# A change to a kernel

A Trainium2 kernel in raw Bass. Each change is traced through the code before it is run; then its result is given, and at the end why.

## The inputs

The reference program's inputs, by name, type and shape:

~~~text
x: float32 [4, 256, 128]
ctx_512: float32 [4, 1601, 64]
L0_attn_Wq: float32 [128, 256]
L0_attn_Wk: float32 [128, 256]
L0_attn_Wv: float32 [128, 256]
L0_attn_Wo: float32 [256, 128]
L0_xattn_Wk: float32 [128, 128]
L0_xattn_bk: float32 [128]
L0_xattn_Wq: float32 [128, 128]
L0_xattn_bq: float32 [128]
L0_xattn_Wv: float32 [128, 128]
L0_xattn_bv: float32 [128]
L0_xattn_Wck: float32 [64, 128]
L0_xattn_bck: float32 [128]
L0_xattn_Wcq: float32 [128, 128]
L0_xattn_bcq: float32 [128]
L0_xattn_Wcv: float32 [64, 128]
L0_xattn_bcv: float32 [128]
L0_xattn_Wp: float32 [128, 128]
L0_xattn_bp: float32 [128]
L0_ffn_gate_W: float32 [8, 128]
L0_ffn_W_gate: float32 [8, 512, 128]
L0_ffn_W_up: float32 [8, 512, 128]
L0_ffn_W_down: float32 [8, 128, 512]
L1_attn_w_qkv: float32 [3072, 128]
L1_attn_w_fproj: float32 [64, 32]
L1_attn_b_fproj: float32 [64]
L1_attn_w_out: float32 [128, 1024]
L1_attn_b_out: float32 [128]
L1_xattn_ln1_g: float32 [128]
L1_xattn_ln1_b: float32 [128]
L1_xattn_ln2_g: float32 [128]
L1_xattn_ln2_b: float32 [128]
L1_xattn_a1_wq: float32 [16, 128, 32]
L1_xattn_a1_wk: float32 [16, 128, 32]
L1_xattn_a1_wv: float32 [16, 128, 32]
L1_xattn_a1_li1_w: float32 [512, 128]
L1_xattn_a1_li1_b: float32 [128]
L1_xattn_a1_lnx_g: float32 [128]
L1_xattn_a1_lnx_b: float32 [128]
L1_xattn_a1_lny_g: float32 [128]
L1_xattn_a1_lny_b: float32 [128]
L1_xattn_a1_ln3_g: float32 [128]
L1_xattn_a1_ln3_b: float32 [128]
L1_xattn_a1_li2_w: float32 [128, 512]
L1_xattn_a1_li2_b: float32 [512]
L1_xattn_a1_li3_w: float32 [512, 128]
L1_xattn_a1_li3_b: float32 [128]
L1_xattn_a2_wq: float32 [16, 128, 32]
L1_xattn_a2_wk: float32 [16, 64, 32]
L1_xattn_a2_wv: float32 [16, 64, 32]
L1_xattn_a2_li1_w: float32 [512, 128]
L1_xattn_a2_li1_b: float32 [128]
L1_xattn_a2_lnx_g: float32 [128]
L1_xattn_a2_lnx_b: float32 [128]
L1_xattn_a2_lny_g: float32 [64]
L1_xattn_a2_lny_b: float32 [64]
L1_xattn_a2_ln3_g: float32 [128]
L1_xattn_a2_ln3_b: float32 [128]
L1_xattn_a2_li2_w: float32 [128, 512]
L1_xattn_a2_li2_b: float32 [512]
L1_xattn_a2_li3_w: float32 [512, 128]
L1_xattn_a2_li3_b: float32 [128]
L1_ffn_centroids: float32 [8, 128]
L1_ffn_ln_g: float32 [8, 128]
L1_ffn_ln_b: float32 [8, 128]
L1_ffn_w1: float32 [8, 512, 128]
L1_ffn_b1: float32 [8, 512]
L1_ffn_w2: float32 [8, 128, 512]
L1_ffn_b2: float32 [8, 128]
~~~

## The kernel

This version passes the check below. Parts that the changes do not touch are left out, as marked.

~~~python
from contextlib import ExitStack
import numpy as np
import concourse.bass as bass
from concourse import mybir
F32 = mybir.dt.float32
BF16 = mybir.dt.bfloat16
ALU = mybir.AluOpType
ACT = mybir.ActivationFunctionType
AX = mybir.AxisListType
P = 128
B = 4
N = 256
C = 128
CC = 64
T_CTX = 1601
# ... lines 16 to 18 left out
H = 16
BH = B * H
E = 8
F = 512
FB = F // P
# ... lines 24 to 29 stand in the diff
K_PART = {1: (0, 1, 2, 0, 1, 0), 2: (0, 1, 0, 1, 2, 0)}
class Sem:
    def __init__(self, ctx, nc, name):
        self.s = ctx.enter_context(nc.semaphore(name))
        self.base = CREDIT
    def at(self, n):
        return n + self.base
    def passed(self, n):
        self.base += n
class K:
    def __init__(self):
        self.sems = {}
def columns(widths):
    at, n = {}, 0
    for name, w in widths:
        at[name] = (n, w)
# ... lines 46 to 71 left out
def stage_setup(nc, k, ctx, d):
    def sb(name, shape, dt=F32):
        return ctx.enter_context(nc.sbuf_tensor(name, shape, dt))
    k.ps = ctx.enter_context(nc.psum_tensor("ps", [P, 8, 512], F32))
# ... lines 76 to 78 left out
    k.identb = sb("identb", [P, P], BF16)
    k.mask_qk = sb("mask_qk", [P, P], BF16)
# ... lines 81 to 86 stand in the diff
    k.ln_st = sb("ln_st", [P, NT, 6])
    k.ln_mv = sb("ln_mv", [P, NT, 2])
    k.ln_lg = sb("ln_lg", [P, NT])
    k.ln_rs = sb("ln_rs", [P, NT])
    for name in ("loaded", "filled", "mm", "read", "read2", "mm2", "st1", "st2", "act", "act2", "pool", "vec",
                 "scores", "scores_read", "negmax", "shift_t", "shift_in", "st_ready", "exp_done",
                 "probs_used", "out_read", "masked", "ops0", "ops1", "ops2", "ops3", "weights0", "weights1",
                 "wrote0", "wrote1", "wrote2", "wrote3", "vwrote0", "vwrote1", "vwrote2", "vwrote3", "values0", "values1", "divided", "inverted", "out"):
        k.sems[name] = Sem(ctx, nc, name)
    sems = k.sems
    with nc.Block() as block:
        @block.sync
        def _(sp):
            for s in sems.values():
                sp.sem_inc(s.s, CREDIT)
            sp.dma_start(k.col[:, :], d["col"]).then_inc(sems["loaded"].s, 16)
            sp.dma_start(k.row[:, :], d["row"].broadcast_to([P, ROW_N])).then_inc(sems["loaded"].s, 16)
            sp.dma_start(k.x[:, :, :], d["x"].rearrange("(t p) c -> p t c", p=P)).then_inc(sems["loaded"].s, 16)
    with nc.Block() as block:
        @block.sync
        def _(sp):
            sp.wait_ge(sems["loaded"].s, sems["loaded"].at(48))
        @block.gpsimd
        def _(g):
            f = sems["filled"]
            g.memset(k.ident[:, :], 0.0).then_inc(f.s, 1)
            g.memset(k.mask_qk[:, :], 0.0).then_inc(f.s, 1)
            g.memset(k.mask_kq[:, :], 0.0).then_inc(f.s, 1)
# ... lines 115 to 121 stand in the diff
                            base=0, pattern=[[-1, P]], channel_multiplier=1).then_inc(f.s, 1)
            g.affine_select(out=k.mask_kq[:, :], in_=k.mask_kq[:, :], compare_op=ALU.is_ge, fill=NEG,
# ... lines 124 to 134 stand in the diff
    with nc.Block() as block:
        @block.vector
        def _(v):
# ... lines 138 to 150 left out
            if gain is not None:
# ... lines 152 to 154 left out
                v.tensor_tensor(dst[:, :, :], dst[:, :, :], g3, ALU.mult).then_inc(vec.s, 1)
                v.wait_ge(vec.s, vec.at(4))
                v.tensor_tensor(dst[:, :, :], dst[:, :, :], b3, ALU.add).then_inc(vec.s, 1)
# ... lines 158 to 163 stand in the diff
            a.activation(k.ln_rs[:, :], k.ln_lg[:, :], ACT.Exp, scale=-0.5).then_inc(act.s, 1)
    vec.passed(nv[0])
    act.passed(2)
def stage_transpose(nc, k, src, outs):
    mm, read = k.sems["mm"], k.sems["read"]
# ... lines 169 to 187 left out
def stage_load(nc, k, moves):
    loaded = k.sems["loaded"]
    with nc.Block() as block:
        @block.sync
        def _(sp):
            for dst, src in moves:
                sp.dma_start(dst, src).then_inc(loaded.s, 16)
# ... lines 195 to 211 stand in the diff
                if p == m0 and (mn == 1 or rep):
                    self.moves[-1] = (mp, ms, mn + 1, m0, True)
                    continue
                if p == m0 + mn and not rep:
# ... lines 216 to 225 stand in the diff
        self.DP = max(D, 32)
        self.G = P // self.DP
        self.NB = H // self.G
        self.ap = nc.dram_tensor(name, (B * self.NB, T, P), F32, kind="Internal").ap()
    def store(self, sp, sem, b, t0, n, tile):
        sp.dma_start(self.ap[bass.ds(b * self.NB, self.NB), t0:t0 + n, :].rearrange("k t c -> t k c"),
                     tile[0:n, :].rearrange("p (k c) -> p k c", c=P)).then_inc(sem.s, 16)
RING = 4
LAG = 2
def stage_project(nc, k, name, heads, values):
    mm, read, act, vec, pool = (k.sems[n] for n in ("mm", "read", "act", "vec", "pool"))
    wrote = [k.sems["wrote%d" % n] for n in range(RING)]
    vwrote = [k.sems["vwrote%d" % n] for n in range(RING)]
    units = [(item, c) for item in heads for c in range(2)]
    U = len(units)
    NV = NT if values else 0
    stored = [0] * RING
# ... lines 243 to 249 stand in the diff
    with ExitStack() as ctx:
        full = ctx.enter_context(nc.sbuf_tensor(name + "_full", [P, RING, 512], F32))
        rest = ctx.enter_context(nc.sbuf_tensor(name + "_rest", [P, RING, 512], F32))
        part = ctx.enter_context(nc.sbuf_tensor(name + "_part", [P, RING, 3, 512], BF16))
        if values:
            vt = ctx.enter_context(nc.sbuf_tensor(name + "_vt", [P, RING, H * DP], F32))
            if DP > D:
# ... lines 257 to 263 stand in the diff
                for u, ((srcT, w, bias, scr, row0), c) in enumerate(units):
                    pe.wait_ge(vec.s, vec.at(halves(u - 4)))
# ... lines 266 to 272 left out
            def _(a):
                for u in range(U + LAG):
# ... lines 275 to 283 left out
                    if u >= LAG:
                        w_ = u - LAG
                        a.wait_ge(pool.s, pool.at(w_ + 1))
                        a.activation(part[:, w_ % RING, 1, :], rest[:, w_ % RING, :], ACT.Copy).then_inc(act.s, 1)
            @block.vector
            def _(v):
                for u in range(U + LAG):
                    if u < U:
                        v.wait_ge(act.s, act.at(firsts(u)))
                        v.wait_ge(wrote[u % RING].s, wrote[u % RING].at(before[u]))
                        v.tensor_copy(part[:, u % RING, 0, :], full[:, u % RING, :]).then_inc(vec.s, 1)
# ... lines 295 to 299 left out
                for t in range(NV):
# ... lines 301 to 306 left out
                    else:
                        v.tensor_tensor(o, i, vbias.rearrange("p (h d) -> p h d", d=D), ALU.add).then_inc(read.s, 1)
# ... lines 309 to 315 left out
            def _(sp):
# ... lines 317 to 324 left out
                for n in range(RING):
                    sp.wait_ge(wrote[n].s, wrote[n].at(stored[n]))
# ... lines 327 to 341 left out
def stage_attention(nc, k, name, T, scale, mask, qs, ks, vals, out):
# ... lines 343 to 345 left out
    passes, R, G, DP = qs.passes, qs.R, vals.G, vals.DP
    SR = 64 if fp32 else 96
    NSH = 1 if fp32 else 2
    RS = R if fp32 else SR
    ident = k.ident if fp32 else k.identb
    NS = BH // G
    KT = KT_CTX if cross else 2
    NBUF = 4
    CW = 401
    if cross:
        slots = [(qt, g, 1, c) for g in range(G) for qt in range(2) for c in range(4)]
    elif mask == "causal":
        slots = [(0, 0, G, 0), (1, 0, 2, 0), (1, 2, 2, 0)]
# ... lines 359 to 365 stand in the diff
         "scores", "scores_read", "negmax", "shift_t", "shift_in", "st_ready", "exp_done", "probs_used",
# ... lines 367 to 376 stand in the diff
        qb = sb("qb", [SR + NSH, NBUF, passes, G, N], dt)
        kb = sb("kb", [SR + NSH, NBUF, passes, G, T], dt)
        vs = sb("vs", [P, 2, KT, P])
        prob = sb("prob", [P, 2, 1024])
        pm = sb("pm", [P, 2, 2, G, P]) if mask == "after" else None
        mxp = sb("mxp", [P, 2 * G, 4]) if cross else None
        mx = sb("mx", [P, 2, 2 * G])
        negm = sb("negm", [P, 2, 2 * G, NSH], dt)
        sums = sb("sums", [P, 2, 2 * N])
# ... lines 386 to 395 left out
        with nc.Block() as block:
# ... lines 397 to 407 stand in the diff
                    sp.dma_start(vs[:, vb, 0:n // P, :],
                                 v[0:n, :].rearrange("(k p) c -> p k c", p=P)).then_inc(arrived[vb].s, 16)
                    if cross:
                        sp.dma_start(vs[0:TAIL, vb, KT - 1, :], v[n:T, :]).then_inc(arrived[vb].s, 16)
                def load(s, buf, more=NBUF):
                    sp.wait_ge(probs_used.s, s * NG + probs_used.base)
                    if more > 2:
                        load_qk(s + 3, (buf + 3) % NBUF)
                    if more > 0:
                        load_values(s + 1, (buf + 1) % 2)
                sp.wait_ge(filled.s, filled.at(NF))
# ... lines 419 to 421 left out
                rounds(sp, NS - NBUF, NBUF, load)
                for r in range(NBUF):
                    load(NS - NBUF + r, r, more=NBUF - 1 - r)
# ... lines 425 to 434 stand in the diff
                    for g in range(g0, g0 + ng):
                        o = bank[:, (g - g0) * n:(g - g0 + 1) * n]
                        r = rows_of(0, False)
                        ins = pe.matmul(o, qb[0:r, buf, 0, g, qt * P:(qt + 1) * P], kb[0:r, buf, 0, g, k0:k0 + n],
                                        start=True, stop=True)
                        if mask == "causal":
                            ins = pe.matmul(o[:, n - P:n], k.identb[:, :], k.mask_qk[:, :],
                                            start=False, stop=True, skip_group_check=True)
                    ins.then_inc(scores.s, 1)
                def shift_rows(s, buf):
                    pe.wait_ge(negmax.s, (s + 1) + negmax.base)
# ... lines 446 to 451 left out
                    ins.then_inc(shift_t.s, 1)
                def transposed_scores(s, buf, grp):
                    ring = (buf * NG + grp) % 2
                    if grp == 0:
                        pe.wait_ge(shift_in.s, (s + 1) + shift_in.base)
                    pe.wait_ge(exp_done.s, (s * NG + (grp - 1)) + exp_done.base)
# ... lines 458 to 471 left out
                def weigh(s, buf, grp, between=()):
                    ring = (buf * NG + grp) % 2
                    pe.wait_ge(exp_done.s, (s * NG + (grp + 1)) + exp_done.base)
                    if grp == 0:
                        pe.wait_ge(out_read.s, s + out_read.base)
                        pe.wait_ge(arrived[buf % 2].s,
                                   (s - buf % 2) * (8 * NVD) + (16 * NVD + arrived[buf % 2].base))
                    if mask == "after":
                        pe.wait_ge(masked.s, (s * NG + (grp + 1)) + masked.base)
# ... lines 481 to 487 stand in the diff
                                o = k.ps[g * DP:(g + 1) * DP, 6, (N if ones else 0):(2 * N if ones else N)]
                                pr = prob[0:rows, ring, c:c + N - q0]
                                if ones or mask != "after":
                                    ins = pe.matmul(o[:, q0:N], w, pr, start=(kt == 0 and not ones), stop=last,
                                                    skip_group_check=True)
                                    continue
                                ins = pe.matmul(o[:, kt * P:(kt + 1) * P], w, pm[:, ring, kt, g, :], start=(kt == 0),
                                                stop=last, skip_group_check=True)
                                if kt == 1:
                                    ins = pe.matmul(o[:, 0:P], w, pr[:, 0:P], start=False, stop=last,
                                                    skip_group_check=True)
                            if kt == groups[grp][-1] and not ones:
# ... lines 500 to 509 stand in the diff
                            score_slot(s + 2, (buf + 2) % NBUF, j)
                        if grp < NG - 1:
# ... lines 512 to 520 stand in the diff
                        score_slot(r, r, j)
                shift_rows(0, 0)
                transposed_scores(0, 0, 0)
# ... lines 524 to 536 stand in the diff
                            n = P if mask == "causal" and qt == 0 else N
# ... lines 538 to 545 stand in the diff
                        v.tensor_reduce(mx[:, buf % 2, :], mxp[:, :, :], AX.X, ALU.max).then_inc(vec.s, 1)
                        v.wait_ge(vec.s, s * VI + (1 + vec.base))
                    if fp32:
                        v.tensor_scalar(high, mx[:, buf % 2, :], -1.0, None, ALU.mult).then_inc(negmax.s, 1)
                    else:
                        v.tensor_scalar(high, mx[:, buf % 2, :], -1.0, None, ALU.mult).then_inc(vec.s, 1)
# ... lines 552 to 562 stand in the diff
                    ins = v.reciprocal(d_, d_)
                    if piece == PIECES - 1:
                        ins.then_inc(inverted.s, 1)
                def both(s, buf, more=True):
# ... lines 567 to 572 stand in the diff
                    maxima(r, r)
                rounds(v, NS - NBUF, NBUF, both)
                for r in range(NBUF):
                    both(NS - NBUF + r, r, more=(r < NBUF - 3))
            @block.scalar
            def _(a):
                def shift(s, buf):
                    a.wait_ge(shift_t.s, (s + 1) + shift_t.base)
# ... lines 581 to 583 left out
                    ins.then_inc(shift_in.s, 1)
                def step(s, buf, more=True):
                    for grp in range(NG):
# ... lines 587 to 589 left out
                        a.wait_ge(st_ready.s, (s * NG + (grp + 1)) + st_ready.base)
                        a.wait_ge(probs_used.s, (s * NG + (grp - 1)) + probs_used.base)
                        banks = k.ps[:, 2 + 2 * ring:4 + 2 * ring, :].rearrange("p a b -> p (a b)")
                        a.activation(prob[0:rows, ring, 0:n], banks[0:rows, 0:n], ACT.Exp,
                                     scale=scale).then_inc(exp_done.s, 1)
                        if grp == min(1, NG - 1) and more:
# ... lines 596 to 608 stand in the diff
                            g_.memset(buf[r:r + 32, :, :, :, :], 0.0).then_inc(filled.s, 1)
                g_.memset(kb[SR:SR + NSH, :, 0, :, :], 1.0).then_inc(filled.s, 1)
                g_.wait_ge(filled.s, filled.at(NF))
                def masks(s, buf):
                    keep = k.keep_kq[:, :].unsqueeze(1).broadcast_to([P, G, P])
                    for kt in range(2):
                        ring = (buf * NG + kt) % 2
                        g_.wait_ge(exp_done.s, (s * NG + (kt + 1)) + exp_done.base)
                        g_.wait_ge(probs_used.s, (s * NG + (kt - 1)) + probs_used.base)
# ... lines 618 to 620 left out
                def divide(s, buf):
                    g_.wait_ge(inverted.s, (s + 1) + inverted.base)
                    g_.tensor_tensor(out[:, bass.ds(s * N, N)], sums[:, buf % 2, 0:N], sums[:, buf % 2, N:2 * N],
                                     ALU.mult).then_inc(divided.s, 1)
                def both(s, buf, more=True):
                    if mask == "after" and more:
                        masks(s + 1, (buf + 1) % NBUF)
                    divide(s, buf)
                if mask == "after":
                    masks(0, 0)
# ... lines 631 to 637 stand in the diff
        s_.passed(n_)
def stage_output(nc, k, terms, w, bias):
    mm2, vec = k.sems["mm2"], k.sems["vec"]
    nb = w.shape[1] // C
    with nc.Block() as block:
        @block.gpsimd
        def _(g):
            if bias is not None:
                g.tensor_tensor(k.x[:, :, :], k.x[:, :, :], bias.unsqueeze(1).broadcast_to([P, NT, C]),
                                ALU.add).then_inc(k.sems["pool"].s, 1)
# ... lines 648 to 658 left out
        def _(v):
            if bias is not None:
                v.wait_ge(k.sems["pool"].s, k.sems["pool"].at(1))
# ... lines 662 to 667 left out
    if bias is not None:
        k.sems["pool"].passed(1)
def stage_project_rotary(nc, k, w1, wf, qs, ks, values):
    mm, read, vec, pool, act = (k.sems[n] for n in ("mm", "read", "vec", "pool", "act"))
    wrote = (k.sems["wrote0"], k.sems["wrote1"])
    D = 64
    units = [(which, j, c) for which in "qk" for j in range(8) for c in range(2)]
    vunits = [(t, half) for t in range(NT) for half in range(2)]
    vwrote = [k.sems["vwrote%d" % n] for n in range(RING)]
    with ExitStack() as ctx:
        vt = ctx.enter_context(nc.sbuf_tensor("rot_vt", [P, RING, H * D], F32))
# ... lines 679 to 693 left out
        with nc.Block() as block:
# ... lines 695 to 730 left out
            def _(a):
                for u, (t, half) in enumerate(vunits):
                    a.wait_ge(mm.s, mm.at(len(units) + u + 1))
                    a.wait_ge(vwrote[t % RING].s, vwrote[t % RING].at(16 * (t // RING)))
                    a.activation(vt[:, t % RING, half * 512:(half + 1) * 512], k.ps[:, 4 + u % 4, :],
                                 ACT.Copy).then_inc(act.s, 1)
            @block.sync
            def _(sp):
                for u, (which, j, c) in enumerate(units):
                    sp.wait_ge(pool.s, pool.at(2 * u + 2))
                    dst = (qs if which == "q" else ks).ap[0].rearrange("(b r) s t -> r b (s t)", b=B)
# ... lines 742 to 758 left out
def stage_context(nc, k, name, wk, wv, kbias, vbias, scratch, vals, ctxT=None, ctx_rows=None,
                  gain=None, shift=None):
    norm = ctx_rows is not None
    D, DP = vals.D, vals.DP
    HD = H * D
    widths = [401, 400, 400, 400]
    starts = [0, 401, 801, 1201]
    units = [(j, c) for j in range(HD // P) for c in range(4)]
    U = len(units)
# ... lines 768 to 774 stand in the diff
    VN = [len(range(r, KT_CTX, RING)) * 16 for r in range(RING)]
    mm, read, act, vec, pool, loaded = (k.sems[n] for n in ("mm", "read", "act", "vec", "pool", "loaded"))
    wrote = [k.sems["wrote%d" % n] for n in range(RING)]
    vwrote = [k.sems["vwrote%d" % n] for n in range(RING)]
    va, vv = act.base + NA - 2 * U, vec.base + NV - 2 * U
    with ExitStack() as ctx:
        def sb(n, shape, dtype=F32):
            return ctx.enter_context(nc.sbuf_tensor(name + "_" + n, shape, dtype))
# ... lines 783 to 785 left out
        part = sb("part", [P, RING, 3, 401], BF16)
        vt = sb("vt", [P, RING, H * DP])
# ... lines 788 to 793 left out
        with nc.Block() as block:
            @block.gpsimd
            def _(g):
                if norm:
                    g.memset(rows[:, KT_CTX - 1, :], 0.0)
# ... lines 799 to 805 stand in the diff
                with sp.Fori(0, B) as b:
                    sp.wait_ge(mm.s, b * MM + mm.base)
                    if norm:
                        src = ctx_rows[bass.ds(b * T_CTX, T_CTX), :]
                        sp.dma_start(rows[:, 0:KT_CTX - 1, :], src[0:T_CTX - TAIL, :].rearrange(
                            "(t p) c -> p t c", p=P)).then_inc(loaded.s, 16)
                        sp.dma_start(rows[0:TAIL, KT_CTX - 1, :], src[T_CTX - TAIL:T_CTX, :]).then_inc(loaded.s, 16)
                    else:
                        sp.dma_start(cT[:, :], ctxT[:, bass.ds(b * T_CTX, T_CTX)]).then_inc(loaded.s, 16)
# ... lines 815 to 822 left out
                for n in range(RING):
                    sp.wait_ge(wrote[n].s, wrote[n].at(B * U // RING * ND))
                    sp.wait_ge(vwrote[n].s, vwrote[n].at(B * VN[n]))
            @block.tensor
            def _(pe):
                with pe.Fori(0, B) as b:
# ... lines 829 to 845 left out
                    for t in range(KT_CTX):
                        n = P if t < KT_CTX - 1 else TAIL
                        pe.wait_ge(read.s, b * RD + ((NTR + t - 3 if t > 3 else NTR) + read.base))
                        pe.matmul(k.ps[0:n, 4 + t % 4, 0:HD], cT[:, t * P:t * P + n], wv,
# ... lines 850 to 855 stand in the diff
                        a.activation(lg[:, :], mv[:, :, 1], ACT.Ln, bias=k.eps[:, 0:1]).then_inc(act.s, 1)
                        a.wait_ge(act.s, b * NA + (1 + act.base))
                        a.activation(rs[:, :], lg[:, :], ACT.Exp, scale=-0.5).then_inc(act.s, 1)
                    for u in range(U + LAG):
                        if u < U:
# ... lines 861 to 864 left out
                            if kbias is None:
                                a.activation(o, i, ACT.Copy).then_inc(act.s, 1)
                            else:
                                a.activation(o, i, ACT.Identity, bias=kbias).then_inc(act.s, 1)
                        if u >= LAG:
                            w_, W = u - LAG, widths[units[u - LAG][1]]
                            a.wait_ge(pool.s, b * U + (w_ + 1 + pool.base))
                            a.activation(part[:, w_ % RING, 1, 0:W], rest[:, w_ % RING, 0:W],
                                         ACT.Copy).then_inc(act.s, 1)
            @block.vector
            def _(v):
# ... lines 876 to 887 left out
                with v.Fori(0, B) as b:
# ... lines 889 to 908 left out
                    for u in range(U + LAG):
                        if u < U:
                            W = widths[units[u][1]]
                            v.wait_ge(act.s, b * NA + (firsts(u) + va))
                            s_ = wrote[u % RING]
                            v.wait_ge(s_.s, b * (U // RING * ND) + (u // RING * ND + s_.base))
                            v.tensor_copy(part[:, u % RING, 0, 0:W], full[:, u % RING, 0:W]).then_inc(vec.s, 1)
                        if u >= LAG:
                            w_, W = u - LAG, widths[units[u - LAG][1]]
                            v.wait_ge(act.s, b * NA + (seconds(w_, U) + va))
                            v.tensor_tensor(part[:, w_ % RING, 2, 0:W], rest[:, w_ % RING, 0:W],
                                            part[:, w_ % RING, 1, 0:W], ALU.subtract).then_inc(vec.s, 1)
# ... lines 921 to 939 left out
def stage_logits(nc, k, w, dst, scale):
    mm, vec = k.sems["mm"], k.sems["vec"]
# ... lines 942 to 954 left out
def stage_sinkhorn(nc, k, la):
    mm, vec, act = k.sems["mm"], k.sems["vec"], k.sems["act"]
    with ExitStack() as ctx:
        def sb(n, shape):
            return ctx.enter_context(nc.sbuf_tensor("sink_" + n, shape, F32))
# ... lines 960 to 968 left out
        with nc.Block() as block:
            @block.vector
            def _(v):
                with v.Fori(0, SINK_ITERS) as i:
# ... lines 973 to 991 left out
                    v.tensor_tensor(la[:, :, :], la[:, :, :], over_tiles(lc[:, :]), ALU.subtract).then_inc(vec.s, 1)
# ... lines 993 to 998 stand in the diff
                    a.wait_ge(vec.s, i * 10 + (3 + vec.base))
# ... lines 1000 to 1007 left out
            def _(pe):
                with pe.Fori(0, SINK_ITERS) as i:
# ... lines 1010 to 1012 left out
                    pe.matmul(k.ps[:, 1, 0:E], k.ones[0:E, :], dg[:, :], start=True, stop=True).then_inc(mm.s, 1)
# ... lines 1014 to 1019 left out
def stage_top(nc, k, name, score, weight, top, gains=None):
    vec = k.sems["vec"]
    with ExitStack() as ctx:
        def sb(n, shape):
            return ctx.enter_context(nc.sbuf_tensor(name + "_" + n, shape, F32))
# ... lines 1025 to 1055 left out
def stage_experts(nc, k, name, srcT, w_in, w_down, weight, gated):
    mm, mm2, read, act, vec = (k.sems[n] for n in ("mm", "mm2", "read", "act", "vec"))
    weights = (k.sems["weights0"], k.sems["weights1"])
    nw = 2 if gated else 1
    U = 2 * FB
    with ExitStack() as ctx:
        def sb(n, shape, dtype=F32):
            return ctx.enter_context(nc.sbuf_tensor(name + "_" + n, shape, dtype))
# ... lines 1064 to 1069 left out
        with nc.Block() as block:
            @block.sync
            def _(sp):
                def load(e, par):
                    sp.wait_ge(mm2.s, e * 2 + (mm2.base - 2))
                    sp.dma_start(wi[:, par, :], w_in[bass.ds(e, 1), :, :].rearrange("e c f -> (e c) f")).then_inc(
                        weights[par].s, 16)
                    sp.dma_start(wd[:, par, :], w_down[bass.ds(e, 1), :, :].rearrange("e c f -> (e c) f")).then_inc(
                        weights[par].s, 16)
# ... lines 1079 to 1158 left out
    mm, read = k.sems["mm"], k.sems["read"]
# ... lines 1160 to 1182 left out
def stage_mlp(nc, k, name, srcT, w2, b2, w3, bias):
    mm, mm2, act, vec = (k.sems[n] for n in ("mm", "mm2", "act", "vec"))
# ... lines 1185 to 1223 left out
def stage_add(nc, k, dst, a, b=None):
# ... lines 1225 to 1231 left out
def stage_sigmoid_of_best(nc, k, logits, best, weight):
    vec, act = k.sems["vec"], k.sems["act"]
    with nc.Block() as block:
# ... lines 1235 to 1245 left out
        def _(a):
            a.wait_ge(vec.s, vec.at(1))
            a.activation(best[:, :], best[:, :], ACT.Exp, scale=-1.0).then_inc(act.s, 1)
    vec.passed(3)
    act.passed(1)
STOP = 6
def decoder(nc, d, out):
    k = K()
    with ExitStack() as whole:
        def sb_in(ctx, name, shape, dtype=F32):
            return ctx.enter_context(nc.sbuf_tensor(name, shape, dtype))
# ... lines 1257 to 1262 left out
        with ExitStack() as ctx:
# ... lines 1264 to 1277 left out
            if STOP > 1:
                stage_transpose(nc, k, k.x, [(k.xT, None, None)])
                with ExitStack() as c2:
# ... lines 1281 to 1287 stand in the diff
                             (k.xT, sub(w0, W0, "xcq"), col("xcq"), qc, 0)]
                    stage_project(nc, k, "p1", heads, (k.xT, sub(w0, W0, "xv"), row("xv"), v1))
                    stage_context(nc, k, "c0", sub(wc0, WC0, "ck", CC), sub(wc0, WC0, "cv", CC), col("xck"),
                                  row("xcv"), kc, vc, ctxT=d["ctxT"])
                    stage_attention(nc, k, "a1", N, 8 ** -0.5, "causal", q1, k1, v1, o1)
                    stage_attention(nc, k, "ac", T_CTX, 8 ** -0.5, None, qc, kc, vc, oc)
# ... lines 1294 to 1321 left out
        if STOP > 4:
            with ExitStack() as ctx:
# ... lines 1324 to 1332 left out
                for unit in ("a1", "a2"):
                    ln = "ln1" if unit == "a1" else "ln2"
                    stage_load(nc, k, [(wx[:, :], d["w" + unit])])
                    stage_norm(nc, k, k.x, k.x, row(ln + "_g"), row(ln + "_b"))
                    stage_add(nc, k, keep, k.x)
# ... lines 1338 to 1344 stand in the diff
                        if unit == "a1":
                            outs.append((yT, col(unit + "lny_g"), col(unit + "lny_b")))
                        stage_transpose(nc, k, z, outs)
                        qa, ka = WX["q"][0], WX["k"][0]
                        heads = [(k.xT, wx[:, qa + j * P:qa + (j + 1) * P], None, qs, j * P) for j in range(4)]
# ... lines 1350 to 1353 left out
                        if unit == "a2":
                            stage_context(nc, k, "c1", sub(wc1, WC1, "k", CC), sub(wc1, WC1, "v", CC), None,
                                          None, ks, vv, ctx_rows=d["ctx"], gain=col("a2lny_g", rows=CC),
# ... lines 1357 to 1384 left out
        with nc.Block() as block:
            @block.sync
            def _(sp):
                o = k.sems["out"]
# ... lines 1389 to 1475 left out
~~~

## The check

Each version is built for the chip and then run in the instruction-level simulator with its race detector on. The run must end, and the outputs must be finite and agree with the reference within bounds. A version can fail by a data race, a semaphore race, a deadlock, NaN or inf, wrong values, a read of memory that it has not written, or a refusal by the build. The simulator fills memory that was never written with NaN and refuses most reads of bytes that still belong to an earlier tile.

## Change 1, to the kernel above

~~~diff
--- before.py
+++ after.py
@@ -24,6 +24,7 @@
 EPS = 1e-5
 CREDIT = 16
 NEG = -1e30
+EXP_LN = "natural_log_exp_and_others"
 SINK_ITERS = 20
 SINK_EPS = 0.05
 Q_PART = {1: (0, 0, 0, 1, 1, 2), 2: (0, 0, 1, 1, 0, 2)}
@@ -81,6 +82,7 @@
     k.mask_kq = sb("mask_kq", [P, P], BF16)
     k.keep_kq = sb("keep_kq", [P, P])
     k.ones = sb("ones", [P, P])
+    k.spread = sb("spread", [P, P])
     k.col = sb("col", [P, COL_N])
     k.row = sb("row", [P, ROW_N])
     k.eps = sb("eps", [P, 1])
@@ -115,7 +117,8 @@
             g.memset(k.keep_kq[:, :], 0.0).then_inc(f.s, 1)
             g.memset(k.ones[:, :], 1.0).then_inc(f.s, 1)
             g.memset(k.eps[:, :], EPS).then_inc(f.s, 1)
-            g.wait_ge(f.s, f.at(6))
+            g.memset(k.spread[:, :], 0.0).then_inc(f.s, 1)
+            g.wait_ge(f.s, f.at(7))
             g.affine_select(out=k.ident[:, :], in_=k.ident[:, :], compare_op=ALU.not_equal, fill=1.0,
                             base=0, pattern=[[-1, P]], channel_multiplier=1).then_inc(f.s, 1)
             g.affine_select(out=k.mask_qk[:, :], in_=k.mask_qk[:, :], compare_op=ALU.is_ge, fill=NEG,
@@ -124,11 +127,14 @@
                             base=0, pattern=[[1, P]], channel_multiplier=-1).then_inc(f.s, 1)
             g.affine_select(out=k.keep_kq[:, :], in_=k.keep_kq[:, :], compare_op=ALU.is_ge, fill=1.0,
                             base=0, pattern=[[1, P]], channel_multiplier=-1).then_inc(f.s, 1)
-            g.wait_ge(f.s, f.at(10))
+            for h in range(0, P, 32):
+                g.affine_select(out=k.spread[:, h:h + 32], in_=k.spread[:, h:h + 32], compare_op=ALU.not_equal,
+                                fill=1.0, base=-(h + 31), pattern=[[0, 32]], channel_multiplier=1).then_inc(f.s, 1)
+            g.wait_ge(f.s, f.at(15))
             g.tensor_copy(k.identb[:, :], k.ident[:, :]).then_inc(f.s, 1)
-            g.wait_ge(f.s, f.at(11))
+            g.wait_ge(f.s, f.at(16))
     sems["loaded"].passed(48)
-    sems["filled"].passed(11)
+    sems["filled"].passed(16)
 def stage_norm(nc, k, src, dst, gain=None, shift=None):
     vec, act = k.sems["vec"], k.sems["act"]
     nv = [0]
@@ -158,6 +164,7 @@
                 nv[0] = 5
         @block.scalar
         def _(a):
+            a.preload_act_table_set(EXP_LN)
             a.wait_ge(vec.s, vec.at(2))
             a.activation(k.ln_lg[:, :], k.ln_mv[:, :, 1], ACT.Ln, bias=k.eps[:, 0:1]).then_inc(act.s, 1)
             a.wait_ge(act.s, act.at(1))
@@ -195,17 +202,19 @@
             sp.wait_ge(loaded.s, loaded.at(16 * len(moves)))
     loaded.passed(16 * len(moves))
 class Scratch:
-    def __init__(self, nc, name, D, T, which, exact=False):
+    def __init__(self, nc, name, D, T, which, exact=False, thin=False):
         self.D, self.T = D, T
         self.exact = exact
         self.passes = 1 if exact or 6 * D <= P else 2
         self.spp = 1 if exact else 6 // self.passes
         self.R = D * self.spp
-        self.ap = nc.dram_tensor(name, (self.passes, BH * D, self.spp, T), F32 if exact else BF16,
-                                 kind="Internal").ap()
+        self.thin = thin
+        shape = (3, BH * D, T) if thin else (self.passes, BH * D, self.spp, T)
+        self.ap = nc.dram_tensor(name, shape, F32 if exact else BF16, kind="Internal").ap()
         part = (Q_PART if which == "q" else K_PART)[self.passes]
+        self.part = part
         self.moves = []
-        for n, p in enumerate(part):
+        for n, p in enumerate(part if not thin else ()):
             ps, sl = divmod(n, self.spp) if not exact else (0, 0)
             if self.moves and self.moves[-1][0] == ps:
                 mp, ms, mn, m0, rep = self.moves[-1]
@@ -216,10 +225,28 @@
                     self.moves[-1] = (mp, ms, mn + 1, m0, False)
                     continue
             self.moves.append((ps, sl, 1, p, False))
+        self.stores = 1 if thin else len(self.moves)
+        self.loads = 6 if thin else self.passes
     def store(self, sp, sem, row0, tile, col0, width):
+        if self.thin:
+            sp.dma_start(self.ap[:, bass.ds(row0, P), col0:col0 + width].rearrange("a r t -> r a t"),
+                         tile[:, :, :]).then_inc(sem.s, 16)
+            return
         for ps, slot, n, part, rep in self.moves:
             i = tile[:, part:part + 1, :].broadcast_to([P, n, width]) if rep else tile[:, part:part + n, :]
             sp.dma_start(self.ap[ps, bass.ds(row0, P), slot:slot + n, col0:col0 + width], i).then_inc(sem.s, 16)
+    def load(self, sp, sem, dst, s, G):
+        D, R = self.D, self.R
+        if self.thin:
+            for n, part in enumerate(self.part):
+                ps, slot = divmod(n, self.spp)
+                sp.dma_start(dst[slot * D:(slot + 1) * D, ps, :, :],
+                             self.ap[part][bass.ds(s * (G * D), G * D), :].rearrange(
+                                 "(g d) t -> d g t", g=G)).then_inc(sem.s, 16)
+            return
+        for ps in range(self.passes):
+            v = self.ap[ps].rearrange("r s t -> (r s) t")[bass.ds(s * (G * R), G * R), :]
+            sp.dma_start(dst[0:R, ps, :, :], v.rearrange("(g r) t -> r g t", g=G)).then_inc(sem.s, 16)
 class Values:
     def __init__(self, nc, name, D, T):
         self.D, self.T = D, T
@@ -243,7 +270,7 @@
     before = []
     for u, (item, c) in enumerate(units):
         before.append(stored[u % RING])
-        stored[u % RING] += 16 * 2 * len(item[3].moves)
+        stored[u % RING] += 16 * 2 * item[3].stores
     if values:
         vsrc, vw, vbias, vals = values
         D, DP = vals.D, vals.DP
@@ -257,7 +284,7 @@
                 with nc.Block() as block:
                     @block.vector
                     def _(v):
-                        v.memset(vt[:, :, :], 0.0)
+                        v.memset(vt[:, :, :], 1.0)
         with nc.Block() as block:
             @block.tensor
             def _(pe):
@@ -359,7 +386,11 @@
     else:
         slots = [(qt, g, 2, 0) for qt in range(2) for g in range(0, G, 2)]
     groups = [[kt] for kt in range(KT)] if G == 4 else [[0, 1]]
-    NSL, NG = len(slots), len(groups)
+    NG = len(groups)
+    folded = DP > vals.D
+    if folded:
+        slots.insert((len(slots) + 1) // NG - 1, None)
+    NSL = len(slots)
     PIECES = 2 if NSL == 2 else 4
     (scores, scores_read, negmax, shift_t, shift_in, st_ready, exp_done, probs_used, out_read,
      masked, vec, filled, divided, inverted) = (k.sems[n] for n in (
@@ -367,10 +398,10 @@
          "out_read", "masked", "vec", "filled", "divided", "inverted"))
     ops = [k.sems["ops%d" % n] for n in range(NBUF)]
     arrived = [k.sems["values%d" % n] for n in range(2)]
-    NDMA = 2 * passes
+    NDMA = qs.loads + ks.loads
     NVD = 2 if cross else 1
     VI = cross + (not fp32)
-    NF = 5 if RS > R else 1
+    NF = (5 if RS > R else 1) + folded
     with ExitStack() as ctx:
         def sb(n, shape, dtype=F32):
             return ctx.enter_context(nc.sbuf_tensor(name + "_" + n, shape, dtype))
@@ -397,11 +428,8 @@
             @block.sync
             def _(sp):
                 def load_qk(s, buf):
-                    for p in range(passes):
-                        for dst, scr in ((qb, qs), (kb, ks)):
-                            v = scr.ap[p].rearrange("r s t -> (r s) t")[bass.ds(s * (G * R), G * R), :]
-                            sp.dma_start(dst[0:R, buf, p, :, :],
-                                         v.rearrange("(g r) t -> r g t", g=G)).then_inc(ops[buf].s, 16)
+                    for dst, scr in ((qb, qs), (kb, ks)):
+                        scr.load(sp, ops[buf], dst[:, buf, :, :, :], s, G)
                 def load_values(s, vb):
                     v = vals.ap[bass.ds(s, 1), :, :].rearrange("s t c -> (s t) c")
                     n = (KT - 1) * P if cross else T
@@ -425,10 +453,13 @@
             @block.tensor
             def _(pe):
                 def score_slot(s, buf, j):
-                    qt, g0, ng, c = slots[j]
                     if j == 0:
                         pe.wait_ge(ops[buf].s, (s - buf) * (16 * NDMA // NBUF) + (16 * NDMA + ops[buf].base))
                     pe.wait_ge(scores_read.s, (s * NSL + (j - 1)) + scores_read.base)
+                    if slots[j] is None:
+                        spread_denominators(s, (buf + 1) % 2, buf * NSL + j)
+                        return
+                    qt, g0, ng, c = slots[j]
                     bank = k.ps[:, (buf * NSL + j) % 2, :]
                     n = CW if cross else (P if mask == "causal" and qt == 0 else N)
                     k0 = c * (CW - 1)
@@ -481,7 +512,7 @@
                     for kt in groups[grp]:
                         rows = tile_rows(kt)
                         last = kt == KT - 1
-                        for ones in (False, True):
+                        for ones in (False,) if folded else (False, True):
                             for g in range(G):
                                 c, q0 = st_columns(g, kt)
                                 w = k.ones[0:rows, 0:DP] if ones else vs[0:rows, buf % 2, kt, g * DP:(g + 1) * DP]
@@ -500,10 +531,19 @@
                                 for j in between:
                                     score_slot(s + 2, (buf + 2) % NBUF, j)
                     ins.then_inc(probs_used.s, 1)
+                def spread_denominators(m, par, index):
+                    pe.wait_ge(out_read.s, (m - 2) + out_read.base)
+                    pe.matmul(k.ps[:, index % 2, 0:N], k.spread[:, :], sums[:, par, 0:N],
+                              start=True, stop=True).then_inc(scores.s, 1)
+                def last_denominators(s):
+                    index = NS * NSL + (s - (NS - 2))
+                    pe.wait_ge(scores_read.s, index - 1 + scores_read.base)
+                    spread_denominators(s + 2, (s - 1) % 2, index)
                 def step(s, buf, more=NBUF):
                     for grp in range(NG):
                         here = range(grp * NSL // NG, (grp + 1) * NSL // NG) if more > 1 else ()
-                        ahead = here if NG == 1 else here[0:(len(here) + 1) // 2]
+                        ahead, here = (here, ()) if NG == 1 else (here[0:max(0, len(here) - 2)],
+                                                                  here[max(0, len(here) - 2):])
                         if NG == 1 and more > 0:
                             shift_rows(s + 1, buf + 1)
                         for j in ahead:
@@ -512,9 +552,13 @@
                             transposed_scores(s, buf, grp + 1)
                         elif more > 0:
                             transposed_scores(s + 1, (buf + 1) % NBUF, 0)
+                        for j in here[0:len(here) - 1]:
+                            score_slot(s + 2, (buf + 2) % NBUF, j)
                         if NG > 1 and grp == 0 and more > 0:
                             shift_rows(s + 1, buf + 1)
-                        weigh(s, buf, grp, here[len(ahead):])
+                        weigh(s, buf, grp, here[len(here) - 1:] if here else ())
+                        if folded and grp == 0 and more <= 1:
+                            last_denominators(NS - 1 - more)
                 pe.wait_ge(filled.s, filled.at(NF))
                 for r in range(2):
                     for j in range(NSL):
@@ -524,13 +568,22 @@
                 rounds(pe, NS - NBUF, NBUF, step)
                 for r in range(NBUF):
                     step(NS - NBUF + r, r, more=NBUF - 1 - r)
+                if folded:
+                    last_denominators(NS)
             @block.vector
             def _(v):
                 def maxima(s, buf, between=None):
                     v.wait_ge(negmax.s, (s - 1) + negmax.base)
-                    for j, (qt, g0, ng, c) in enumerate(slots):
+                    held = 0
+                    for j, slot in enumerate(slots):
                         v.wait_ge(scores.s, (s * NSL + (j + 1)) + scores.base)
                         bank = k.ps[:, (buf * NSL + j) % 2, :]
+                        if slot is None:
+                            v.tensor_copy(sums[:, (buf + 1) % 2, N:2 * N], bank[:, 0:N]).then_inc(scores_read.s, 1)
+                            held = j + 1
+                            v.wait_ge(scores_read.s, (s * NSL + (j + 1)) + scores_read.base)
+                            continue
+                        qt, g0, ng, c = slot
                         if cross:
                             i, o = bank[:, 0:CW], mxp[:, qt * G + g0, c:c + 1]
                         else:
@@ -538,8 +591,8 @@
                             i = bank[:, 0:ng * n].rearrange("p (g n) -> p g n", g=ng)
                             o = mx[:, buf % 2, qt * G + g0:qt * G + g0 + ng]
                         v.tensor_reduce(o, i, AX.X, ALU.max).then_inc(scores_read.s, 1)
-                        if between and j < PIECES:
-                            between(j)
+                        if between and held <= j < PIECES + held and (held or not folded):
+                            between(j - held)
                     v.wait_ge(scores_read.s, (s + 1) * NSL + scores_read.base)
                     high = negm[:, buf % 2, :, 0]
                     if cross:
@@ -552,11 +605,11 @@
                         v.wait_ge(vec.s, s * VI + (VI + vec.base))
                         v.scalar_tensor_tensor(out=negm[:, buf % 2, :, 1], in0=mx[:, buf % 2, :], scalar=-1.0, in1=high,
                                                op0=ALU.mult, op1=ALU.subtract).then_inc(negmax.s, 1)
-                    for piece in range(NSL, PIECES):
+                    for piece in range(NSL - held, PIECES):
                         if between:
                             between(piece)
                 def invert(s, buf, piece):
-                    if piece == 0:
+                    if piece == 0 and not folded:
                         v.wait_ge(out_read.s, (s + 1) + out_read.base)
                     w_ = N // PIECES
                     d_ = sums[:, buf % 2, N + piece * w_:N + (piece + 1) * w_]
@@ -567,6 +620,12 @@
                     if more:
                         maxima(s + 3, (buf + 3) % NBUF, lambda piece: invert(s, buf, piece))
                     else:
+                        if folded:
+                            index = NS * NSL + (buf - (NBUF - 3))
+                            v.wait_ge(scores.s, index + 1 + scores.base)
+                            v.tensor_copy(sums[:, buf % 2, N:2 * N],
+                                          k.ps[:, index % 2, 0:N]).then_inc(scores_read.s, 1)
+                            v.wait_ge(scores_read.s, index + 1 + scores_read.base)
                         for piece in range(PIECES):
                             invert(s, buf, piece)
                 for r in range(3):
@@ -596,13 +655,17 @@
                             shift(s + 1, (buf + 1) % NBUF)
                     a.wait_ge(divided.s, (s - 1) + divided.base)
                     a.wait_ge(probs_used.s, (s + 1) * NG + probs_used.base)
-                    a.activation(sums[:, buf % 2, :], k.ps[:, 6, :], ACT.Copy).then_inc(out_read.s, 1)
+                    n = N if folded else 2 * N
+                    a.activation(sums[:, buf % 2, 0:n], k.ps[:, 6, 0:n], ACT.Copy).then_inc(out_read.s, 1)
                 shift(0, 0)
                 rounds(a, NS - NBUF, NBUF, step)
                 for r in range(NBUF):
                     step(NS - NBUF + r, r, more=(r < NBUF - 1))
             @block.gpsimd
             def _(g_):
+                if folded:
+                    g_.memset(sums[:, :, 0:N], 0.0).then_inc(filled.s, 1)
+                    g_.wait_ge(filled.s, filled.at(1))
                 if RS > R:
                     for buf in (kb, qb):
                         for r in (32, 64):
@@ -631,7 +694,7 @@
                 rounds(g_, NS - NBUF, NBUF, both)
                 for r in range(NBUF):
                     both(NS - NBUF + r, r, more=(r < NBUF - 1))
-    for s_, n_ in [(scores, NS * NSL), (scores_read, NS * NSL), (negmax, NS), (shift_t, NS), (shift_in, NS),
+    for s_, n_ in [(scores, NS * NSL + 3 * folded), (scores_read, NS * NSL + 3 * folded), (negmax, NS), (shift_t, NS), (shift_in, NS),
                    (st_ready, NS * NG), (exp_done, NS * NG), (probs_used, NS * NG), (out_read, NS), (divided, NS), (inverted, NS),
                    (masked, NS * NG if mask == "after" else 0), (vec, VI * NS), (filled, NF)] \
             + [(o, NS // NBUF * 16 * NDMA) for o in ops] + [(o, NS // 2 * 16 * NVD) for o in arrived]:
@@ -768,7 +831,7 @@
     NTR = 4 if norm else 0
     RD = NTR + KT_CTX
     MM = NTR + U + KT_CTX
-    ND = 16 * len(scratch.moves)
+    ND = 16 * scratch.stores
     NV = 2 * U + (3 if norm else 0)
     NA = 2 * U + (2 if norm else 0)
     NLOAD = 32 if norm else 16
@@ -799,7 +862,7 @@
             @block.vector
             def _(v):
                 if DP > D:
-                    v.memset(vt[:, :, :], 0.0)
+                    v.memset(vt[:, :, :], 1.0)
         with nc.Block() as block:
             @block.sync
             def _(sp):
@@ -850,6 +913,8 @@
                                   start=True, stop=True).then_inc(mm.s, 1)
             @block.scalar
             def _(a):
+                if norm:
+                    a.preload_act_table_set(EXP_LN)
                 with a.Fori(0, B) as b:
                     if norm:
                         a.wait_ge(vec.s, b * NV + (2 + vec.base))
@@ -993,6 +1058,7 @@
                     v.wait_ge(vec.s, i * 10 + (10 + vec.base))
             @block.scalar
             def _(a):
+                a.preload_act_table_set(EXP_LN)
                 with a.Fori(0, SINK_ITERS) as i:
                     a.wait_ge(vec.s, i * 10 + (2 + vec.base))
                     a.activation(ex[:, :, :], la[:, :, :], ACT.Exp).then_inc(act.s, 1)
@@ -1281,7 +1347,7 @@
                     o1 = sb_in(c2, "o1", [P, BH // 4 * N])
                     oc = sb_in(c2, "oc", [P, BH // 4 * N])
                     q1, k1 = Scratch(nc, "q1", 8, N, "q"), Scratch(nc, "k1", 8, N, "k")
-                    qc, kc = Scratch(nc, "qc", 8, N, "q"), Scratch(nc, "kc", 8, T_CTX, "k")
+                    qc, kc = Scratch(nc, "qc", 8, N, "q", thin=True), Scratch(nc, "kc", 8, T_CTX, "k", thin=True)
                     v1, vc = Values(nc, "v1", 8, N), Values(nc, "vc", 8, T_CTX)
                     heads = [(k.xT, sub(w0, W0, "xq"), col("xq"), q1, 0),
                              (k.xT, sub(w0, W0, "xk"), col("xk"), k1, 0),
@@ -1338,7 +1404,8 @@
                     stage_norm(nc, k, k.x, z)
                     with ExitStack() as c2:
                         T = N if unit == "a1" else T_CTX
-                        qs, ks = Scratch(nc, unit + "q", 32, N, "q"), Scratch(nc, unit + "k", 32, T, "k")
+                        qs, ks = (Scratch(nc, unit + which, 32, n, which, thin=(unit == "a2"))
+                                  for which, n in (("q", N), ("k", T)))
                         vv = Values(nc, unit + "v", 32, T)
                         oo = sb_in(c2, unit + "o", [P, BH // 4 * N])
                         outs = [(k.xT, col(unit + "lnx_g"), col(unit + "lnx_b"))]
~~~

### Trace

1. Hunks in order.
   - `EXP_LN` is added, with `a.preload_act_table_set` in stage_norm, stage_context and stage_sinkhorn.
   - `k.spread` [128,128] F32: memset, four affine_selects, `filled` counts 7, 15, 16.
   - `Scratch` gains `thin`, `stores`, `loads` and `load`; the DRAM shape becomes (3, BH*D, T).
   - `before`/`stored` and `ND` use `stores`; the pads of `vt` become 1.0.
   - stage_attention gains `folded`, a `None` slot, `NDMA`, `NF`, a reordered `step`, spread matmuls into banks 0/1, copies into `sums[.., N:2N]`, a shorter ACT copy of bank 6, and a gpsimd memset of `sums`. Totals of scores and scores_read gain the term `3 * folded` beside NS*NSL.
   - The callers make qc/kc and the a2 q/k scratches thin.

2. Setup counts. Memsets of ident, mask_qk, mask_kq, keep_kq, ones, eps and spread make 7, matching `f.at(7)`. Four old selects reach 11, four new ones 15, the tensor_copy 16; `passed(16)` agrees. The new selects work on disjoint 32-column slices. For h=32 the expression is p-63, so the fill 1.0 goes to partition 63, columns 32 to 63. As lhsT, `k.spread` thus copies row h+31 of the moving operand to output rows h..h+31.

3. Is row h+31 the denominator? With D=8, DP=32, G=4, `vt` holds 1.0 in columns 8..31 of each head, provided the evacuation writes only D columns (`vbias.rearrange("p (h d) -> p h d", d=D)` shows the width). `w = vs[.., g*DP:(g+1)*DP]` then makes output row g*32+31 the sum of the same `pr` over all key tiles. The removed ones matmul used the same `pr` and q0. A folded "after" mask would sum `pm` instead, but the printed D=8 calls are "causal" and None. Pad rows of `out` become about 1 rather than 0; whether the output weight is zero there is in lines left out.

4. Slot insertion. Causal: 3 slots, NG=2, insert at 1, so NSL=4 with slots real, None, real, real. Cross: 32 slots, NG=13, insert at 33//13-1=1, so NSL=33. Group 0 is range(0,2) in both, so None is its last slot and is issued inside weigh(s, 0). Bank `(buf*NSL+j)%2` stays in sequence at NSL=33, since four units give 132, an even number. The wait of `j-1` scores_read frees the bank two slots back.

5. Which unit is spread? `score_slot(m)` reads `sums[:, (m+1)%2, 0:N]` after out_read >= m-2, meaning units up to m-3 are copied; the parity of m-3 equals that of m+1. On the vector queue, `both(s)` runs `maxima(s+3)`, whose None branch writes `sums[:, (buf+4)%2, N:2N]`, the parity of s. m=3 needs out_read 1 and takes unit 0. m=0, 1, 2 take the memset zeros, and no `between` inverts those.

6. Could the PE read unwritten `sums`? All 128 rows enter the contraction, so NaN there would spread. gpsimd memsets `sums[:, :, 0:N]` and increments filled; D=8 gives R=48 < 96, so the others are four memsets plus the ones row: 6, equal to NF=5+1. PE waits `filled.at(NF)` first. The early `filled.at(1)` wait can be met only by its own memset. N:2N is always copied before a reciprocal.

7. Could ACT overwrite `sums[par, 0:N]` under the spread? Spread m, reading unit m-3, is issued in PE step m-2. The next writer is unit m-1, whose ACT copy waits `probs_used` at m*NG, signalled by a later matmul; the Trainium skill states in its TensorE page that matmuls complete in program order. At m=2 (zeros, parity 1) the writer is unit 1, also later. Ordered.

8. Could the vector copy overwrite N:2N while gpsimd divides unit s-2? Copying unit s follows the spread that needed out_read s+1; ACT's copy of unit s waited divided >= s-1, which covers s-2. Divide s reads both halves after inverted s+1, and that chain passes through ACT's copy. Closed.

9. Inversion pieces. Causal: held=2, j=2,3 give pieces 0,1 and `range(NSL - held, PIECES)` gives 2,3. Cross: j=2..5 give 0..3 and the range from 31 is empty. The self-wait on scores_read after the copy orders the same-engine read. Not folded, held=0 restores the old conditions.

10. Does the reorder deadlock? In cross step s group 0, slot 0 of s+2 waits the penultimate read of unit s+1, done in `both(s-2)`; that needs only scores from step s-1 and, unfolded, out_read s-1. The spread needs out_read >= s, which `weigh` group 0 already waited. ACT's copy of s-1 needs divided s-2, hence unit s-3 inverted, hence `maxima(s)`, whose scores came in step s-2. Slot order ahead, middle, last is preserved; for NG=1, `here` becomes empty and every slot is in `ahead`.

11. Tail. Units 13, 14, 15 remain. PE step 14 (more=1) calls last_denominators(14): index NS*NSL, parity 1, out_read 14. Step 15: parity 0, out_read 15. After the loop: parity 1, out_read 16. Vector uses NS*NSL+(buf-1) for buf 1, 2, 3: the same indices, banks 0, 1, 0. Last normal slot used bank 1. ACT's unit 15 needs divided 14, reached once `both(13)` consumes step 14's spread. Three extra counts match `3 * folded`.

12. Thin scratch. Store moves [128,3,width] in one DMA, so `stores`=1 matches project and context counts. Load for D=8 puts part n at rows 8n..8n+7; for D=32, n//3 selects the pass and 32*(n%3) the rows. Formerly rows were d*spp+slot; now slot*D+d, on q and k alike, so products pair correctly. NDMA=12, 16*12/4=48 is whole, and four rounds total 768. The sync queue waits filled NF before loading over zeroed rows. Both AP sides keep partitions in dim 0.

13. Preloading: the Trainium skill lists a set named `natural_log_exp_and_others` holding both exp and ln, which fits these stages. The method's builder behaviour is not shown.

14. Legality: the spread matmul is F32 by F32, 256 columns in one bank; the vector copy has one PSUM input. Growth is 512 bytes per partition for `k.spread`.

15. Weighing: no printed line yields a fault. The riskiest access is the spread read of `sums`, closed by the out_read wait and later probs_used. Residual doubt lies in the nonzero pad rows meeting unseen output weights and in the preload call. The forecast is a pass.

Verdict before the run: it passes the check (chance of passing: 82 in 100).

### Result

The version passed the check.

## Why change 1 passed

A near version read memory that it had not written, or went out of bounds:

~~~text
RuntimeError: Attempt to read data for sbuf tensor a0_sums (id: 35) accessed memory that's potentially conflicting with
  - p0_part (line 258, 
~~~

From that version to this one (the hunks that bear on the fault; 16 others are left out):

~~~diff
--- before.py
+++ after.py
@@ -643,5 +665,5 @@
             def _(g_):
                 if folded:
-                    g_.memset(sums[:, 1, 0:N], 0.0).then_inc(filled.s, 1)
+                    g_.memset(sums[:, :, 0:N], 0.0).then_inc(filled.s, 1)
                     g_.wait_ge(filled.s, filled.at(1))
                 if RS > R:
~~~

The easiest break is the first use of `sums` by the new spread matmul. `spread_denominators` waits `(m - 2) + out_read.base` and reads `sums[:, par, 0:N]` with `par` equal to `(m + 1) % 2`. For units 0 and 1 the thresholds are two and one below the base, so they pass at once: unit 0 reads half 1 and unit 1 reads half 0 before ScalarE has copied anything. Unit 2 reads half 1 again, before unit 1 is copied there. Only `g_.memset(sums[:, :, 0:N], 0.0)` supplies these bytes, and PE starts after `filled.at(NF)`.

The near version zeroed only `sums[:, 1, 0:N]`. Half 0 then still held earlier bytes, and its message reports a read of `a0_sums` that may conflict with `p0_part`. The message does not name the reading instruction; likely it is unit 1's spread. The call that makes `a0` is not printed, but the memset line is shared by every folded stage.

The deciding rule is the checker's refusal of bytes belonging to an earlier tile, stated by the check and shown in the message. Later units are ordered by `out_read`, and unit m-1 overwrites the half only after `probs_used` from later matmuls. What the narrow memset would do on a chip is not run.

The trace in hindsight. The forecast was right. No step of it fails. Step 6 decided it, with step 5: units 0, 1 and 2 take the memset zeros, and PE waits `filled.at(NF)`. Its recount of six fills, four plus the ones row plus `sums`, matches `NF` for D=8 in bf16.

Step 3 rested on left-out lines, both the evacuation width of `vt` and the output weight at the pad rows. Step 13 rested on unseen builder behaviour for the preload. The pass settles these doubts for the check: the pad rows do no harm, and the preload builds and runs. Steps 10 and 11 are borne out too, since the reordered loop and the three tail spreads ended.

To carry over. When a software pipeline begins reading a double buffer before its producer has run, work out which half each prologue trip reads and check that every such half is filled under a wait.
